# A change to a kernel

A Trainium2 kernel in Tile for eight cores. Each change is traced through the code before it is run; then its result is given, and at the end why.

## The inputs

From the reference program:

~~~python
kernel_name = 'mk_adaln_ffn_d1_seqx_r4_936328'
_drawn_inputs = setup_float32
def setup_float32(seed: int=0):
    np.random.seed(seed)
    _w = jnp.asarray
    def _rec_inputs():
        import jax
        import jax.numpy as jnp
        _rk = jax.random.key(0)
        x = -1.394e-06 + 0.9999 * jax.random.normal(jax.random.fold_in(_rk, 1), (16, 256, 512), jnp.float32)
        _lenS = 256 - jax.random.randint(jax.random.fold_in(_rk, 7), (16,), 0, max(1, 256 // 4) + 1, jnp.int32)
        _lenS2 = 256 - jax.random.randint(jax.random.fold_in(_rk, 8), (16,), 0, max(1, 256 // 4) + 1, jnp.int32)
        cond_2048 = -0.00499425 + 1.0058 * jax.random.normal(jax.random.fold_in(_rk, 11), (16, 512), jnp.float32)
        return (x, cond_2048)
    x, cond_2048 = _rec_inputs()
    def _L0_cond_setup():
        import jax, jax.numpy as jnp
        import numpy as np
        B, T, D = (16, 128, 512)
        key = jax.random.key(0)
        k0, k1, k2, k3 = jax.random.split(key, 4)
        scale = 1.0 / np.sqrt(D)
        return {'initial_state': jax.random.normal(k0, (B, D), jnp.float32), 'inputs': jax.random.normal(k1, (B, T, D), jnp.float32), 'W_ih': jax.random.normal(k2, (D, 3 * D), jnp.float32) * scale, 'W_hh': jax.random.normal(k3, (D, 3 * D), jnp.float32) * scale, 'b_ih': jnp.zeros((3 * D,), jnp.float32), 'b_hh': jnp.zeros((3 * D,), jnp.float32)}
    _L0_cond_all = _L0_cond_setup()
    _L0_cond_in = {k: v for k, v in _L0_cond_all.items() if k in ('W_ih', 'W_hh', 'b_ih', 'b_hh')}
    del _L0_cond_all
    def _L0_ffn_setup():
        import jax, jax.numpy as jnp
        import numpy as np
        TOP_K = 2
        key = jax.random.key(0)
        ks = jax.random.split(key, 5)
        B, T, D, E, H = (4, 512, 512, 8, 352)
        s = 1.0 / np.sqrt(D)
        sh = 1.0 / np.sqrt(H)
        return {'x': jax.random.normal(ks[0], (B, T, D), dtype=jnp.float32), 'Wg': jax.random.normal(ks[1], (E, D), dtype=jnp.float32) * s, 'W1': jax.random.normal(ks[2], (E, H, D), dtype=jnp.float32) * s, 'W2': jax.random.normal(ks[3], (E, H, D), dtype=jnp.float32) * s, 'W3': jax.random.normal(ks[4], (E, D, H), dtype=jnp.float32) * sh}
    _L0_ffn_all = _L0_ffn_setup()
    _L0_ffn_in = {k: v for k, v in _L0_ffn_all.items() if k in ('Wg', 'W1', 'W2', 'W3')}
    del _L0_ffn_all
    return {'x': x, 'cond_2048': cond_2048, 'L0_cond_W_ih': _L0_cond_in['W_ih'], 'L0_cond_W_hh': _L0_cond_in['W_hh'], 'L0_cond_b_ih': _L0_cond_in['b_ih'], 'L0_cond_b_hh': _L0_cond_in['b_hh'], 'L0_ffn_Wg': _L0_ffn_in['Wg'], 'L0_ffn_W1': _L0_ffn_in['W1'], 'L0_ffn_W2': _L0_ffn_in['W2'], 'L0_ffn_W3': _L0_ffn_in['W3']}
def setup_float32(seed=0):
    import zlib
    import numpy as np
    out = dict(_drawn_inputs(seed))
    spreads = {'L0_cond_b_ih': (0.0, 0.1), 'L0_cond_b_hh': (0.0, 0.323)}
    factors = {'cond_2048': 3.616}
    for name, (base, spread) in spreads.items():
        noise = np.random.default_rng([zlib.crc32(name.encode()), seed]).standard_normal(out[name].shape)
        drawn = base * np.exp(spread * noise) if base else spread * noise
        out[name] = jnp.asarray(drawn.astype(out[name].dtype))
    for name, factor in factors.items():
        out[name] = (out[name] * factor).astype(out[name].dtype)
    return out
def setup_inputs():
    return {k: jnp.asarray(v).astype(jnp.bfloat16) for k, v in setup_float32(0).items()}
~~~

## The kernel

This version passes the check below.

~~~python
import concourse.bass as bass
import concourse.tile as tile
from concourse import mybir
from concourse.libnrt import PhysicalAddress, get_dma_mask_from_physical, logical_to_physical_core_id
from concourse.masks import make_identity
ACT = mybir.ActivationFunctionType
OP = mybir.AluOpType
F32 = mybir.dt.float32
BF = mybir.dt.bfloat16
L = 8
C = 32
NB = 2
NC = NB * C
PASSES = 3
M = L // 2
PAD = 50
RING = 8
EA = 5
CAP = 256
TOL = 2.0 ** -14
def input_shard_spec():
    ax = ("core_a", "core_b", "hbm")
    return {"x": (ax, None, None), "cond_2048": (ax, None)}
def kernel(tc: tile.TileContext, ins: dict, outs: list) -> None:
    nc = tc.nc
    x, cond = ins["x"], ins["cond_2048"]
    wih, whh = ins["L0_cond_W_ih"], ins["L0_cond_W_hh"]
    bih, bhh = ins["L0_cond_b_ih"], ins["L0_cond_b_hh"]
    wg, w1, w2, w3 = ins["L0_ffn_Wg"], ins["L0_ffn_W1"], ins["L0_ffn_W2"], ins["L0_ffn_W3"]
    out = outs[0]
    NT = 24
    with tc.sbuf_pool(name="const", bufs=1) as cp, tc.sbuf_pool(name="work", bufs=2) as wp:
        w3g = tc.sbuf_pool(name="gru", bufs=1)
        w3p = w3g.__enter__()
        w3sg = tc.sbuf_pool(name="w3s", bufs=2)
        w3s = w3sg.__enter__()
        stage = cp.tile([128, 128], BF, name="stage")
        nc.vector.memset(stage[:], 0.0)
        nc.gpsimd.dma_start(out=stage[0:8, :], in_=cond[:, :].rearrange("b (k p) -> (b k) p", p=128))
        nc.gpsimd.dma_start(out=stage[8:20, :], in_=bih[:].rearrange("(m p) -> m p", p=128))
        nc.gpsimd.dma_start(out=stage[20:32, :], in_=bhh[:].rearrange("(m p) -> m p", p=128))
        nc.gpsimd.dma_start(out=stage[32:64, :], in_=wg[:, :].rearrange("e (k p) -> (e k) p", p=128))
        xt = w3p.tile([128, 4, 512], BF, name="xt")
        xf = x[:, :, :].rearrange("b t d -> (b t) d")
        for k in range(4):
            nc.sync.dma_start_transpose(out=xt[:, k, :], in_=xf[:, k * 128:(k + 1) * 128])
        wih_s = w3p.tile([128, 4, 1536], BF, name="wih_s")
        whh_s = w3p.tile([128, 4, 1536], BF, name="whh_s")
        last = None
        for k in range(4):
            nc.scalar.dma_start(out=wih_s[:, k, :], in_=wih[k * 128:(k + 1) * 128, :])
        for k in range(0, 4, 2):
            last = nc.scalar.dma_start(out=whh_s[:, k:k + 2, :], in_=whh[k * 128:(k + 2) * 128, :].rearrange("(k p) m -> p k m", p=128))
        def late(i):
            tc.add_manual_dep(i.ins, last.ins.name, mybir.DependencyInfo(mybir.DependencyClass.Sync, mybir.DependencyReason.DATA), reason="recurrent weights first")
        w1t = cp.tile([128, 4, 2848], BF, name="w1t")
        w2t = cp.tile([128, 4, 2848], BF, name="w2t")
        nc.gpsimd.memset(w1t[:, :, 2816:2848], 0.0)
        nc.gpsimd.memset(w2t[:, :, 2816:2848], 0.0)
        w3t = cp.tile([128, NT, 512], BF, name="w3t")
        w1f = w1[:, :, :].rearrange("e h d -> (e h) d")
        w2f = w2[:, :, :].rearrange("e h d -> (e h) d")
        w1f = w1[:, :, :].rearrange("e h d -> (e h) d")
        w2f = w2[:, :, :].rearrange("e h d -> (e h) d")
        for k in range(4):
            late(nc.sync.dma_start_transpose(out=w1t[:, k, 0:2816], in_=w1f[:, k * 128:(k + 1) * 128]))
            late(nc.sync.dma_start_transpose(out=w2t[:, k, 0:2816], in_=w2f[:, k * 128:(k + 1) * 128]))
        for k in range(4):
            t = w3s.tile([128, 8, 384], BF, name="w3n")
            nc.gpsimd.memset(t[:, :, 352:384], 0.0)
            late(nc.sync.dma_start(out=t[:, :, 0:352], in_=w3[:, k * 128:(k + 1) * 128, :].rearrange("e p h -> p e h")))
            late(nc.sync.dma_start_transpose(out=w3t[:, :, k * 128:(k + 1) * 128],
                                        in_=t[:].rearrange("p e h -> p (e h)")))
        xres = cp.tile([128, 4, 512], BF, name="xres")
        xv = x[:, :, :].rearrange("b (c l) d -> (b c) l d", l=L)
        for lo in range(2):
            late(nc.sync.dma_start(out=xres[lo * 64:(lo + 1) * 64, :, :], in_=xv[:, lo:L:2, :]))
        ident = cp.tile([128, 128], BF, name="ident")
        make_identity(nc, ident[:])
        ones = cp.tile([128, 1], BF, name="ones")
        nc.vector.memset(ones[:], 1.0)
        iota8 = cp.tile([128, 8], F32, name="iota8")
        nc.gpsimd.iota(iota8[:], pattern=[[1, 8]], base=0, channel_multiplier=0,
                       allow_small_or_imprecise_dtypes=True)
        iota8e = cp.tile([128, 8], F32, name="iota8e")
        nc.gpsimd.iota(iota8e[:], pattern=[[CAP, 8]], base=0, channel_multiplier=0,
                       allow_small_or_imprecise_dtypes=True)
        iotac = cp.tile([128, 128], BF, name="iotac")
        nc.gpsimd.iota(iotac[:], pattern=[[1, 128]], base=0, channel_multiplier=0,
                       allow_small_or_imprecise_dtypes=True)
        iota16 = cp.tile([128, 16], F32, name="iota16")
        nc.gpsimd.iota(iota16[:], pattern=[[1, 16]], base=0, channel_multiplier=0,
                       allow_small_or_imprecise_dtypes=True)
        tok2 = cp.tile([128, 2], F32, name="tok2")
        nc.gpsimd.iota(tok2[:], pattern=[[256, 2]], base=0, channel_multiplier=2,
                       allow_small_or_imprecise_dtypes=True)
        allone = cp.tile([128, 128], BF, name="allone")
        nc.gpsimd.memset(allone[:], 1.0)
        before = cp.tile([128, 128], BF, name="before")
        nc.gpsimd.affine_select(out=before[:], in_=allone[:], compare_op=OP.is_gt, fill=0.0, base=0,
                                pattern=[[1, 128]], channel_multiplier=-1)
        pcol = cp.tile([128, 8], F32, name="pcol")
        nc.gpsimd.memset(pcol[:], 1.0)
        nc.gpsimd.affine_select(out=pcol[:], in_=pcol[:], compare_op=OP.is_ge, fill=0.0, base=0,
                                pattern=[[-16, 8]], channel_multiplier=1)
        nc.gpsimd.affine_select(out=pcol[:], in_=pcol[:], compare_op=OP.is_ge, fill=0.0, base=15,
                                pattern=[[16, 8]], channel_multiplier=-1)
        mod16 = cp.tile([128, 8, 16], F32, name="mod16")
        prow = cp.tile([128, 8, 16], F32, name="prow")
        nc.gpsimd.iota(mod16[:], pattern=[[0, 8], [1, 16]], base=0, channel_multiplier=0,
                       allow_small_or_imprecise_dtypes=True)
        pmod = cp.tile([128, 1], F32, name="pmod")
        nc.gpsimd.iota(pmod[:], pattern=[[0, 1]], base=0, channel_multiplier=1,
                       allow_small_or_imprecise_dtypes=True)
        pdiv = cp.tile([128, 8], F32, name="pdiv")
        psum16 = cp.tile([128, 1], F32, name="psum16")
        nc.vector.tensor_tensor(out=pdiv[:], in0=pcol[:], in1=iota8[:], op=OP.mult)
        nc.vector.tensor_reduce(out=psum16[:], in_=pdiv[:], axis=mybir.AxisListType.X, op=OP.add)
        nc.vector.scalar_tensor_tensor(out=pmod[:], in0=psum16[:], scalar=-16.0, in1=pmod[:], op0=OP.mult, op1=OP.add)
        nc.vector.tensor_scalar(out=prow[:], in0=mod16[:], scalar1=pmod[:], scalar2=None, op0=OP.is_equal)
        rep16 = cp.tile([16, 128], BF, name="rep16")
        nc.vector.tensor_copy(out=rep16[:], in_=prow[0:16].rearrange("p a b -> p (a b)"))
        neg1 = cp.tile([128, 1], BF, name="neg1")
        nc.vector.memset(neg1[:], -1.0)
        hs4 = cp.tile([128, 512, 4], BF, name="hs4")
        hgr = [cp.tile([128, CAP + 1, 4], BF, name=f"hg{i}") for i in range(RING)]
        gidx = [cp.tile([128, 129], mybir.dt.uint16, name=f"gidx{i}") for i in range(2)]
        for t in gidx:
            nc.gpsimd.memset(t[:, 128:129], 0)
        pr = cp.tile([128, 2, 4], F32, name="pr")
        cidx = [cp.tile([128, 2, 2, 8], mybir.dt.uint16, name=f"cidx{i}") for i in range(3)]
        cnt = cp.tile([1, 16], mybir.dt.int32, name="cnt")
        mx = cp.tile([128, 4, 8], F32, name="mx")
        ix = cp.tile([128, 4, 8], mybir.dt.uint32, name="ix")
        s_all = [cp.tile([128, CAP], BF, name=f"s{i}") for i in range(3)]
        b_all = [cp.tile([128, CAP], BF, name=f"b{i}") for i in range(3)]
        for t in s_all + b_all:
            nc.gpsimd.memset(t[:], 0.0)
        parts = [(0, 0, 8), (1, 0, EA), (1, EA, 8)]
        yv = [cp.tile([128, 1 + CAP * (e1 - e0), 4], BF, name=f"yv{i}") for i, (_, e0, e1) in enumerate(parts)]
        for t in yv:
            nc.gpsimd.memset(t[:], 0.0)
        negid = cp.tile([128, 128], BF, name="negid")
        nc.vector.tensor_scalar(out=negid[:], in0=ident[:], scalar1=-1.0, scalar2=None, op0=OP.mult)
        fin = cp.tile([128, 4, NB, C], BF, name="fin")
        hsx = [cp.tile([128, 4, NB, 34], BF, name=f"hsx{i}") for i in range(2)]
        for i in range(2):
            nc.vector.memset(hsx[i][:], 0.0)
        ha = cp.tile([128, 2, L, NC], BF, name="ha")
        hb = cp.tile([128, 2, L, NC], BF, name="hb")
        hh = [ha, hb]
        warm0 = cp.tile([128, 1], BF, name="warm0")
        nc.scalar.activation(out=warm0[:], in_=ones[:], func=ACT.Sigmoid)
        brz = cp.tile([128, 12], F32, name="brz")
        bhn = cp.tile([128, 4, NC], BF, name="bhn")
        wgt = cp.tile([128, 4, 8], BF, name="wgt")
        gi = w3p.tile([128, 12, L, NC], BF, name="gi")
        pxg = tc.psum_pool(name="psx", bufs=1)
        px = pxg.__enter__()
        sm = px.tile([128, 512], F32, name="sm")
        lists = px.tile([128, 512], F32, name="lists")
        bank = [px.tile([128, 512], F32, name=f"bank{i}") for i in range(6)]
        for _ in range(PAD):
            nc.tensor.matmul(sm[0:1, 0:1], lhsT=ones[:], rhs=ones[:], start=True, stop=True, skip_group_check=True)
        def xl(k, l0, l1):
            return xt[:, k, :].rearrange("p (n l) -> p l n", l=L)[:, l0:l1, :]
        junk = w3p.tile([128, 512], BF, name="junk")
        nc.vector.memset(junk[:], 0.0)
        for _ in range(9):
            nc.tensor.matmul(sm[:], lhsT=junk[:, 0:128], rhs=junk[:], start=True, stop=True, skip_group_check=True)
        stp = bank[5][:, 0:64].bitcast(BF)
        nc.tensor.transpose(stp, stage[:], ident[:])
        nc.vector.tensor_copy(out=brz[:], in_=stp[:, 8:20])
        nc.vector.tensor_tensor(out=brz[:, 0:8], in0=brz[:, 0:8], in1=stp[:, 20:28], op=OP.add)
        for kt in range(4):
            nc.vector.tensor_copy(out=bhn[:, kt, :], in_=stp[:, 28 + kt:29 + kt].to_broadcast([128, NC]))
        nc.vector.tensor_copy(out=wgt[:], in_=stp[:, 32:64].rearrange("p (e k) -> p k e", k=4))
        for i in range(2):
            nc.vector.tensor_copy(out=hsx[i][:, :, :, 1], in_=stp[:, 0:8].rearrange("p (b k) -> p k b", k=4))
        held = [sm, lists, bank[0], bank[1], bank[2], bank[3], bank[4], bank[5]]
        def project(g, m, k, l0, l1, first=True):
            nc.tensor.matmul(g, lhsT=wih_s[:, k, m * 128:(m + 1) * 128], rhs=xl(k, l0, l1),
                             start=(k == 0 and first), stop=(k == 3), skip_group_check=True)
        def keep(g, m, l0, l1, dve):
            if dve:
                nc.vector.tensor_scalar(out=gi[:, m, l0:l1], in0=g, scalar1=brz[:, m:m + 1], scalar2=None, op0=OP.add)
            else:
                nc.scalar.activation(out=gi[:, m, l0:l1], in_=g, func=ACT.Identity, bias=brz[:, m:m + 1])
        def whole(m):
            return held[m][:].rearrange("p (l n) -> p l n", l=L)
        def half(t, i):
            return t[:, i * 256:(i + 1) * 256].rearrange("p (l n) -> p l n", l=M)
        def later(i):
            for k in range(4):
                project(half((sm, lists)[i // 2], i % 2), 8 + i, k, M, L, i % 2 == 0)
            yield
            keep(half((sm, lists)[i // 2], i % 2), 8 + i, M, L, False)
            yield
        with tc.manual_schedule(engines={mybir.EngineType.PE, mybir.EngineType.Activation, mybir.EngineType.DVE}):
            for k, m in [(k, m) for k in range(4) for m in range(8)]:
                if (k, m) != (0, 7):
                    if (k, m) == (1, 7):
                        project(whole(m), m, 0, 0, L)
                    project(whole(m), m, k, 0, L)
            for m in range(8):
                keep(whole(m), m, 0, L, m % 2)
            for i in range(4):
                g = half((sm, lists)[i // 2], i % 2)
                for k in range(4):
                    project(g, 8 + i, k, 0, M, i % 2 == 0)
                keep(g, 8 + i, 0, M, i % 2)
        def hs(k):
            return hh[k // 2][:, k % 2].rearrange("p l n -> p (l n)")
        gate = {(g, X): bank[i][:, 0:2 * NC].rearrange("p (m n) -> p m n", m=2)
                for i, (g, X) in enumerate((g, X) for g in "rnz" for X in range(2))}
        def score(j):
            cols = slice((j + 2) % 4 * 128, (j + 2) % 4 * 128 + 128)
            sc = sm[:, j * 8:(j + 1) * 8]
            for k in range(4):
                nc.tensor.matmul(sc, lhsT=hs(k)[:, cols], rhs=wgt[:, k, :], start=(k == 0), stop=(k == 3), skip_group_check=True)
            yield
            scs = wp.tile([128, 8], F32, name="scs")
            nc.vector.tensor_copy(out=scs[:], in_=sc)
            yield
            nc.vector.max(out=mx[:, j, :], in_=scs[:])
            yield
            nc.vector.max_index(out=ix[:, j, :], in_max=mx[:, j, :], in_values=scs[:])
            yield
        def spread(j, engs):
            for X in range(2):
                src = hh[X][:, :, (2 * j + M) % L:(2 * j + M) % L + 2, :].rearrange("p k l n -> p k (l n)")
                dst = hs4[:, j * 128:(j + 1) * 128, 2 * X:2 * X + 2].rearrange("p n k -> p k n")
                if engs[X] is nc.scalar:
                    nc.scalar.copy(out=dst, in_=src)
                else:
                    engs[X].tensor_copy(out=dst, in_=src)
        rt = {}
        oct_ = [cp.tile([128, 2, 2, 8], F32, name=f"oc{i}") for i in range(2)]
        oot_ = [cp.tile([128, 2, 8], BF, name=f"oo{i}") for i in range(2)]
        def gap(n):
            for _ in range(n):
                yield
        def route1(hf, ve):
            js = slice(2 * hf, 2 * hf + 2)
            ixf = wp.tile([128, 2, 2], F32, name="ixf")
            ve.tensor_copy(out=ixf[:], in_=ix[:, js, 0:2].rearrange("p j c -> p c j"))
            yield
            oc = oct_[hf]
            nc.vector.tensor_tensor(out=oc[:].rearrange("p c j e -> p (c j) e"),
                             in0=ixf[:].rearrange("p c j -> p (c j)").unsqueeze(2).to_broadcast([128, 4, 8]),
                             in1=iota8[:].unsqueeze(1).to_broadcast([128, 4, 8]), op=OP.is_equal)
            yield
            oo = oot_[hf]
            ve.tensor_tensor(out=oo[:], in0=oc[:, 0], in1=oc[:, 1], op=OP.add)
            rt[hf] = oc, oo
            yield
        def route2(hf, ve):
            js = slice(2 * hf, 2 * hf + 2)
            oc, oo = rt[hf]
            rp = sm[:, 32 + hf * 16:48 + hf * 16].rearrange("p (j e) -> p j e", e=8)
            nc.tensor.matmul(rp, lhsT=before[:], rhs=oo[:], start=True, stop=False, skip_group_check=True)
            nc.tensor.matmul(rp[:, 1, :], lhsT=allone[:], rhs=oo[:, 0, :], start=False, stop=True, skip_group_check=True)
            tot = sm[0:1, 64 + hf * 8:72 + hf * 8]
            for q in range(2):
                nc.tensor.matmul(tot, lhsT=ones[:], rhs=oo[:, q, :], start=(q == 0), stop=(q == 1), skip_group_check=True)
            yield
            at = wp.tile([128, 2, 8], F32, name="at")
            nc.vector.tensor_tensor(out=at[:], in0=rp, in1=iota8e[:].unsqueeze(1).to_broadcast([128, 2, 8]), op=OP.add)
            yield
            sl = wp.tile([128, 2, 2, 8], F32, name="sl")
            nc.vector.tensor_tensor(out=sl[:].rearrange("p c j e -> p c (j e)"), in0=oc[:].rearrange("p c j e -> p c (j e)"),
                             in1=at[:].rearrange("p j e -> p (j e)").unsqueeze(1).to_broadcast([128, 2, 16]), op=OP.mult)
            yield
            so = wp.tile([128, 2, 2], F32, name="so")
            nc.vector.tensor_reduce(out=so[:].rearrange("p j c -> p c j"), in_=sl[:], axis=mybir.AxisListType.X, op=OP.add)
            sof = so[:].rearrange("p j c -> p (j c)")
            yield
            hi0 = wp.tile([128, 4], F32, name="hi0")
            hi = wp.tile([128, 4], F32, name="hi")
            lo = wp.tile([128, 4], F32, name="lo")
            nc.vector.tensor_scalar(out=hi0[:], in0=sof, scalar1=1.0 / 16, scalar2=-15.0 / 32, op0=OP.mult, op1=OP.add)
            yield
            nc.vector.tensor_scalar(out=hi0[:], in0=hi0[:], scalar1=1.5 * 2.0 ** 23, scalar2=None, op0=OP.add)
            yield
            nc.vector.tensor_scalar(out=hi[:], in0=hi0[:], scalar1=-1.5 * 2.0 ** 23, scalar2=None, op0=OP.add)
            yield
            nc.vector.scalar_tensor_tensor(out=lo[:], in0=hi[:], scalar=-16.0, in1=sof, op0=OP.mult, op1=OP.add)
            rt[hf] = hi, lo, so, sof, tot
            yield
        def route2b(hf, ve):
            hi, lo, so, sof, tot = rt[hf]
            lh0 = wp.tile([128, 4, 16], F32, name="lh0")
            nc.vector.tensor_tensor(out=lh0[:], in0=lo[:].unsqueeze(2).to_broadcast([128, 4, 16]),
                                    in1=iota16[:].unsqueeze(1).to_broadcast([128, 4, 16]), op=OP.is_equal)
            yield
            lh = wp.tile([128, 4, 16], BF, name="lh")
            nc.vector.tensor_tensor(out=lh[:].rearrange("p (j c) s -> p j (c s)", c=2),
                                    in0=lh0[:].rearrange("p (j c) s -> p j (c s)", c=2),
                                    in1=tok2[:].unsqueeze(2).to_broadcast([128, 2, 32]), op=OP.mult)
            hh_ = wp.tile([128, 4, 128], BF, name="hh_")
            for q in range(4):
                yield
                nc.vector.tensor_scalar(out=hh_[:, q, :], in0=iotac[:], scalar1=hi[:, q:q + 1], scalar2=None, op0=OP.is_equal)
            yield
            nc.vector.tensor_scalar(out=cnt[:, hf * 8:hf * 8 + 8], in0=tot, scalar1=1.0, scalar2=None, op0=OP.max)
            rt[hf] = hi, lo, so, sof, lh, hh_
            yield
        def route3(hf, ve):
            js = slice(2 * hf, 2 * hf + 2)
            hi, lo, so, sof, lh, hh_ = rt[hf]
            yield from gap(3)
            g16 = lists[0:16, 256 + hf * 128:384 + hf * 128]
            for q in range(4):
                nc.tensor.matmul(g16, lhsT=lh[:, q, :], rhs=hh_[:, q, :], start=(q == 0), stop=(q == 3), skip_group_check=True)
            gb = wp.tile([16, 128], BF, name="gb")
            yield
            nc.scalar.copy(out=gb[:], in_=g16)
            yield from gap(2)
            gl = lists[:, hf * 128:hf * 128 + 128]
            nc.tensor.matmul(gl, lhsT=rep16[:], rhs=gb[:], start=True, stop=True, skip_group_check=True)
            yield from gap(2)
            nc.vector.tensor_copy(out=gidx[hf][:, 0:128], in_=gl)
            yield
        def route4(hf, ve):
            js = slice(2 * hf, 2 * hf + 2)
            hi, lo, so, sof, lh, hh_ = rt[hf]
            mine = [(w, e0, e1) for w, (h, e0, e1) in enumerate(parts) if h == hf]
            sbs = {}
            for w, e0, e1 in mine:
                yo = wp.tile([128, 4], F32, name="yo")
                ve.tensor_scalar(out=yo[:], in0=sof, scalar1=1.0 - CAP * e0, scalar2=None, op0=OP.add)
                if e1 - e0 < 8:
                    inside = wp.tile([128, 4], F32, name="inside")
                    nc.vector.tensor_scalar(out=inside[:], in0=sof, scalar1=CAP * (e0 or e1) - 0.5, scalar2=None,
                                            op0=OP.is_gt if e0 else OP.is_lt)
                    yield
                    ve.tensor_tensor(out=yo[:], in0=yo[:], in1=inside[:], op=OP.mult)
                yield
                sbs[w] = wp.tile([128, 4, 8], F32, name="sb")
                nc.vector.scalar_tensor_tensor(out=sbs[w][:], in0=yo[:].unsqueeze(2).to_broadcast([128, 4, 8]),
                                               scalar=2.0, in1=pcol[:].unsqueeze(1).to_broadcast([128, 4, 8]),
                                               op0=OP.mult, op1=OP.mult)
                yield
            yield from gap(4)
            for w, e0, e1 in mine:
                nc.tensor.matmul(sm[:, 80 + w * 32:112 + w * 32], lhsT=prow[:].rearrange("p a b -> p (a b)"),
                                 rhs=sbs[w][:].rearrange("p a b -> p (a b)"), start=True, stop=True, skip_group_check=True)
            yield from gap(2)
            for w, e0, e1 in mine:
                nc.vector.tensor_copy(out=cidx[w][:].rearrange("p j c s -> p (j c s)"), in_=sm[:, 80 + w * 32:112 + w * 32])
                yield
            yield
            dm = wp.tile([128, 2], F32, name="dm")
            ve.tensor_tensor(out=dm[:], in0=mx[:, js, 1], in1=mx[:, js, 0], op=OP.subtract)
            yield
            th = wp.tile([128, 2], F32, name="th")
            nc.scalar.activation(out=th[:], in_=dm[:], func=ACT.Tanh, scale=0.5)
            yield
            for c in range(2):
                ve.tensor_scalar(out=pr[:, c, js], in0=th[:], scalar1=c - 0.5, scalar2=0.5, op0=OP.mult, op1=OP.add)
        def run(parts_):
            for part in parts_:
                for _ in part:
                    pass
        def gather(i):
            hf, e = divmod(i, 8)
            nc.gpsimd.indirect_copy(out=hgr[i % RING][:].rearrange("p n k -> p (n k)").bitcast(F32).rearrange("p (n k) -> p n k", k=2),
                                    data=hs4[:, hf * 256:hf * 256 + 256, :].rearrange("p n k -> p (n k)").bitcast(F32).rearrange("p (n k) -> p n k", k=2),
                                    idxs=gidx[hf][:, e * 16:e * 16 + 17], i_know_this_is_slow=True)
        why = "a count of at most CAP tokens, at least one after the max with 1"
        pn = [nc.tensor.shape_register(i) for i in range(16)]
        pg = [nc.tensor.shape_register(16 + i) for i in range(16)]
        an = [nc.scalar.shape_register(i) for i in range(16)]
        a2 = [nc.scalar.shape_register(16 + i) for i in range(8)]
        ay = [nc.scalar.shape_register(24 + i) for i in range(8)]
        cv = {}
        def counts(hf):
            _, v = nc.values_load_multi_w_load_instructions(
                cnt[0:1, hf * 8:hf * 8 + 8], engines=[mybir.EngineType.PE, mybir.EngineType.Activation], min_val=1, max_val=CAP,
                skip_runtime_bounds_check_because=why)
            nc.tensor.move_shape(pn[hf * 8:hf * 8 + 4], [[(1, c)] for c in v[0:4]])
            nc.tensor.move_shape(pg[hf * 8:hf * 8 + 4], [[(4, c)] for c in v[0:4]])
            nc.tensor.move_shape(pn[hf * 8 + 4:hf * 8 + 8], [[(1, c)] for c in v[4:8]])
            nc.tensor.move_shape(pg[hf * 8 + 4:hf * 8 + 8], [[(4, c)] for c in v[4:8]])
            for q in range(0, 8, 4):
                nc.scalar.move_shape(an[hf * 8 + q:hf * 8 + q + 4], [[(1, c)] for c in v[q:q + 4]])
            cv[hf] = v
        def counts2(hf):
            v = cv[hf]
            for q in range(0, 8, 4):
                nc.scalar.move_shape(a2[q:q + 4], [[(1, c), (CAP, 2)] for c in v[q:q + 4]])
                nc.scalar.move_shape(ay[q:q + 4], [[(4, c), (1, 2)] for c in v[q:q + 4]])
        if True:
            def one_step(prev, cur, l, extra=None):
                with tc.manual_schedule(engines={mybir.EngineType.PE, mybir.EngineType.Activation, mybir.EngineType.DVE}):
                    step(prev, cur, l, extra)
            def step(prev, cur, l, extra):
                def hk(k):
                    if l == 0:
                        return prev[:, k, :, 1:33]
                    return hh[k // 2][:, k % 2, l - 1, :]
                def hold(X):
                    if l == 0:
                        return prev[:, 2 * X:2 * X + 2, :, 1:33]
                    return hh[X][:, :, l - 1, :].rearrange("p k (b c) -> p k b c", b=NB)
                def hnew(X):
                    if cur is fin:
                        return fin[:, 2 * X:2 * X + 2, :, :]
                    if l < L - 1:
                        return hh[X][:, :, l, :].rearrange("p k (b c) -> p k b c", b=NB)
                    return cur[:, 2 * X:2 * X + 2, :, 2:34]
                cell(hk, hold, hnew, lambda m: gi[:, m:m + 2, l, :], extra)
            def cell(hk, hold, hnew, gin, extra=None):
                ps = gate
                def inject(gname, X):
                    m0 = {"r": 0, "z": 4, "n": 8}[gname]
                    src = bhn[:, 2 * X:2 * X + 2, :] if gname == "n" else gin(m0 + 2 * X)
                    nc.tensor.matmul(ps[gname, X], lhsT=ident[:], rhs=src, start=True, stop=False, skip_group_check=True)
                def mm(gname, X, ks):
                    m0 = {"r": 0, "z": 4, "n": 8}[gname] + 2 * X
                    for mi in range(2):
                        for k in ks:
                            nc.tensor.matmul(ps[gname, X][:, mi, :],
                                             lhsT=whh_s[:, k, (m0 + mi) * 128:(m0 + mi + 1) * 128],
                                             rhs=hk(k), start=False, stop=False, skip_group_check=True)
                KA, KB, KK = (0, 1), (2, 3), (0, 1, 2, 3)
                inject("r", 0)
                inject("n", 0)
                inject("r", 1)
                inject("z", 1)
                inject("z", 0)
                mm("r", 1, KA)
                mm("r", 0, KA)
                mm("n", 0, KA)
                mm("z", 0, KA)
                mm("r", 0, KB)
                mm("z", 0, KB)
                mm("n", 0, KB)
                mm("r", 1, KB)
                inject("n", 1)
                mm("n", 1, KA)
                mm("n", 1, KB)
                mm("z", 1, KB)
                mm("z", 1, KA)
                if extra:
                    next(extra)
                T = {}
                for X in range(2):
                    for nm in ("r", "z", "zc", "u", "n", "v", "w"):
                        T[nm, X] = wp.tile([128, 2, NC], BF, name=f"{nm}{X}")
                def sig(g, X, scale=1.0, dst=None):
                    nc.scalar.activation(out=T[dst or g, X][:], in_=ps[g, X], func=ACT.Sigmoid, scale=scale)
                def tanh(X):
                    nc.scalar.activation(out=T["n", X][:], in_=T["u", X][:], func=ACT.Tanh)
                def f4(a):
                    return a.rearrange("p k (b c) -> p k b c", b=NB)
                def umul(X):
                    nc.vector.tensor_tensor(out=T["u", X][:], in0=ps["n", X], in1=T["r", X][:], op=OP.mult)
                def uadd(X):
                    nc.vector.tensor_tensor(out=T["u", X][:], in0=T["u", X][:], in1=gin(8 + 2 * X), op=OP.add)
                def vmul(X):
                    nc.vector.tensor_tensor(out=f4(T["v", X][:]), in0=f4(T["z", X][:]), in1=hold(X), op=OP.mult)
                def wmul(X):
                    nc.vector.tensor_tensor(out=T["w", X][:], in0=T["zc", X][:], in1=T["n", X][:], op=OP.mult)
                def hadd(X):
                    nc.vector.tensor_tensor(out=hnew(X), in0=f4(T["v", X][:]), in1=f4(T["w", X][:]), op=OP.add)
                sig("r", 0)
                sig("r", 1)
                sig("z", 0)
                sig("z", 0, -1.0, "zc")
                umul(0)
                uadd(0)
                umul(1)
                vmul(0)
                uadd(1)
                tanh(0)
                sig("z", 1)
                sig("z", 1, -1.0, "zc")
                tanh(1)
                if extra:
                    next(extra)
                wmul(0)
                hadd(0)
                vmul(1)
                wmul(1)
                hadd(1)
            def ends():
                for X in range(2):
                    nc.gpsimd.tensor_copy(out=hh[X][:, :, L - 1, :].rearrange("p k (b c) -> p k b c", b=NB),
                                          in_=hsx[0][:, 2 * X:2 * X + 2, :, 2:34])
            def differ(e0, e1, n):
                d = wp.tile([128, 4, NB, C], BF, name="d")
                d2 = wp.tile([128, 4, NB, C], BF, name="d2")
                q2 = wp.tile([128, 4, NB, C], BF, name="q2")
                chk = sm[0:1, 256:256 + n * NB].rearrange("p (b c) -> p b c", b=NB)
                for X in range(2):
                    ks = slice(2 * X, 2 * X + 2)
                    nc.vector.tensor_tensor(out=d[:, ks, :, 0:n], in0=e1(X), in1=e0(X), op=OP.subtract)
                    nc.vector.tensor_tensor(out=d2[:, ks, :, 0:n], in0=d[:, ks, :, 0:n], in1=d[:, ks, :, 0:n], op=OP.mult)
                    for k in range(2):
                        nc.scalar.activation(out=q2[:, 2 * X + k, :, 0:n], in_=e1(X)[:, k], func=ACT.Square, scale=TOL ** 0.5)
                for k in range(4):
                    nc.tensor.matmul(chk, lhsT=ones[:], rhs=d2[:, k, :, 0:n], start=(k == 0), stop=False, skip_group_check=True)
                    nc.tensor.matmul(chk, lhsT=neg1[:], rhs=q2[:, k, :, 0:n], start=False, stop=(k == 3), skip_group_check=True)
                def verdict():
                    cm = wp.tile([1, 1], F32, name="cm")
                    nc.vector.tensor_reduce(out=cm[:], in_=chk, axis=mybir.AxisListType.XY, op=OP.max)
                    nc.vector.tensor_scalar(out=ci[:], in0=cm[:], scalar1=0.0, scalar2=None, op0=OP.is_gt)
                return verdict
            warm = cp.tile([128, 1], F32, name="warm")
            nc.vector.memset(warm[:], 0.0)
            ci = cp.tile([1, 1], mybir.dt.int32, name="ci")
            for p in range(PASSES):
                for l in range(L):
                    one_step(hsx[(p + 1) % 2], hsx[p % 2], l, later(l) if p == 0 and l < 4 else None)
            spread(0, (nc.gpsimd, nc.gpsimd))
            ends()
            spread(1, (nc.gpsimd, nc.gpsimd))
            for l in range(M):
                if l == 0:
                    run([score(0)])
                if l == 1:
                    run([score(1), route1(0, nc.gpsimd)])
                if l == 2:
                    run([route2(0, nc.vector)])
                if l == 3:
                    run([route2b(0, nc.vector), score(2)])
                    spread(2, (nc.gpsimd, nc.gpsimd))
                one_step(hsx[0], fin if l == M - 1 else None, l)
            late3 = differ(lambda X: hh[X][:, :, M - 1, :].rearrange("p k (b c) -> p k b c", b=NB), lambda X: fin[:, 2 * X:2 * X + 2], C)
            for X in range(2):
                nc.vector.tensor_copy(out=hh[X][:, :, M - 1, :].rearrange("p k (b c) -> p k b c", b=NB), in_=fin[:, 2 * X:2 * X + 2])
            late3()
            run([route3(0, nc.vector)])
            for i in range(4):
                gather(i)
            counts(0)
            counts2(0)
            run([score(3)])
            spread(3, (nc.vector, nc.vector))
            run([route1(1, nc.vector), route4(0, nc.vector)])
            flag = nc.values_load(ci[:], min_val=0, max_val=1)
            with tc.If(flag > 0, preferred_fallthrough_block=False):
                st = hsx[1][:, :, :, 0:32]
                with tc.For_i(0, 2, 1) as rnd:
                    more = nc.values_load(ci[:], min_val=0, max_val=1)
                    with tc.For_i(0, more * (1 + rnd * (C - PASSES - 2)), 1):
                        nc.vector.tensor_copy(out=st, in_=hsx[0][:, :, :, 1:33])
                        with tc.For_i(0, L, 1) as l:
                            cell(lambda k: st[:, k], lambda X: st[:, 2 * X:2 * X + 2], lambda X: st[:, 2 * X:2 * X + 2],
                                 lambda m: gi[:, m:m + 2, bass.ds(l, 1), :].rearrange("p m l n -> p m (l n)"))
                            for X in range(2):
                                nc.vector.tensor_copy(out=hh[X][:, :, bass.ds(l, 1), :].rearrange("p k l (b c) -> p k (l b) c", b=NB),
                                                      in_=st[:, 2 * X:2 * X + 2])
                        differ(lambda X: hsx[0][:, 2 * X:2 * X + 2, :, 2:33], lambda X: st[:, 2 * X:2 * X + 2, :, 0:31], C - 1)()
                        nc.vector.tensor_copy(out=hsx[0][:, :, :, 2:34], in_=st)
                for j in range(4):
                    run([score(j)])
                    spread(j, (nc.gpsimd, nc.gpsimd))
                run([part(0, nc.vector) for part in (route1, route2, route2b, route3, route4)])
                run([route1(1, nc.vector)])
                for i in range(4):
                    gather(i)
                counts(0)
                counts2(0)
            with tc.high_priority():
                nc.scalar.activation(out=warm[:], in_=fin[:, 0, 0, 0:1], func=ACT.Silu)
        w3sg.__exit__(None, None, None)
        w3g.__exit__(None, None, None)
        evg = tc.sbuf_pool(name="moe", bufs=1, reuse_waits="tile")
        evp = evg.__enter__()
        wq = tc.sbuf_pool(name="moew", bufs=3, reuse_waits="tile")
        mp = wq.__enter__()
        every = [evp.tile([128, 8, 512], BF, name=f"every{j}") for j in range(4)]
        if True:
            ccg = tc.collective(replica_groups=[list(range(8))], shared_outs=[t[:] for t in every], sems=4)
            cc = ccg.__enter__()
            ov = out[:, :, :].rearrange("(r b) (c l) d -> (b c) r l d", r=8, l=L)
            def send(js):
                for arm in tc.SwitchCoreId([mybir.EngineType.Pool, mybir.EngineType.SP], n=256):
                    rank = arm.logical % 8
                    first = arm.logical - rank
                    phys = [logical_to_physical_core_id(first + r, arm.pa.node_id) for r in range(8)]
                    for j in js:
                        if rank:
                            to = PhysicalAddress.from_phys(phys[0])
                            cc.remote_dma(every[j][:, rank, :], every[j][:, 0, :], remote_sem=cc.sems[j], local_sem=None,
                                          pid=to.pnc, routing_id=to.rid,
                                          dma_engine_mask=get_dma_mask_from_physical(arm.pa.phys, phys[0]))
                        else:
                            if j == 0:
                                cc.wait_entry_barrier(synchronizes=[every[0][:]])
                            got = sum(bin(get_dma_mask_from_physical(p, phys[0])).count("1") for p in phys[1:])
                            cc.wait_inc(cc.sems[j], got, acquire=[every[j][:]])
                            for lo in range(2):
                                nc.sync.dma_start(out=ov[:, :, (2 * j + M) % L + lo, :], in_=every[j][lo * 64:(lo + 1) * 64, :, :])
            hg, gs = {}, {}
            abt = [t[:].rearrange("p (w n) -> p w n", w=2) for t in bank[0:3]]
            gyt = [t[:].rearrange("p (w n) -> p w n", w=2) for t in bank[3:6]]
            turnc = [0]
            def gy():
                turnc[0] += 1
                return gyt[turnc[0] % 3]
            def place(hf, e):
                w, e0 = [(w, e0) for w, (h, e0, e1) in enumerate(parts) if h == hf and e0 <= e < e1][0]
                return yv[w][:, 1 + (e - e0) * CAP:1 + (e - e0 + 1) * CAP]
            def up(i, viasb=()):
                hf, e = divmod(i, 8)
                gs[i] = mp.tile([128, 3, CAP], BF, name="gs")
                for t, h0 in enumerate((0, 128, 256)):
                    ab = abt[t]
                    for w, wt in enumerate((w1t, w2t)):
                        for k in range(4):
                            nc.tensor.matmul(ab[:, w, :].shape_from_register(pn[i]),
                                             lhsT=wt[:, k, e * 352 + h0:e * 352 + h0 + 128],
                                             rhs=hgr[i % RING][:, 0:CAP, k].shape_from_register(pg[i]),
                                             start=(k == 0), stop=(k == 3), skip_group_check=True)
                    st = s_all[t]
                    nc.scalar.activation(out=st[:, :].shape_from_register(an[i]),
                                         in_=ab[:, 0, :].shape_from_register(an[i]), func=ACT.Silu)
                    if t in viasb:
                        sb_ = b_all[t]
                        nc.scalar.activation(out=sb_[:, :].shape_from_register(an[i]),
                                             in_=ab[:, 1, :].shape_from_register(an[i]), func=ACT.Copy)
                        nc.vector.tensor_tensor(out=gs[i][:, t, :], in0=sb_[:, :], in1=st[:, :], op=OP.mult)
                    else:
                        nc.vector.tensor_tensor(out=gs[i][:, t, :], in0=ab[:, 1, :], in1=st[:, :], op=OP.mult)
                    between(i, t)
            def down(i):
                hf, e = divmod(i, 8)
                for m2 in range(2):
                    y = gy()
                    for mi in range(2):
                        m = 2 * m2 + mi
                        for t, h0 in enumerate((0, 128, 256)):
                            nc.tensor.matmul(y[:, mi, :].shape_from_register(pn[i]),
                                             lhsT=w3t[:, e * 3 + t, m * 128:(m + 1) * 128],
                                             rhs=gs[i][:, t, :].shape_from_register(pn[i]),
                                             start=(t == 0), stop=(t == 2), skip_group_check=True)
                    nc.scalar.activation(
                        out=place(hf, e)[:, :, 2 * m2:2 * m2 + 2].rearrange("p s k -> p k s").shape_from_register(ay[e]),
                        in_=y.shape_from_register(a2[e]), func=ACT.Copy)
            gts = {}
            def pick(w):
                gts[w] = mp.tile([128, 2, 2, 128, 4], BF, name="gt")
                nc.gpsimd.indirect_copy(out=gts[w][:].rearrange("p a c n k -> p (a c n) k").bitcast(F32),
                                        data=yv[w][:].bitcast(F32), idxs=cidx[w][:].rearrange("p j c s -> p (j c s)"),
                                        i_know_this_is_slow=True)
            def merge(j, w, a, b, dif, first=True):
                if first and dif:
                    nc.tensor.matmul(b[:], lhsT=ident[:], rhs=xres[:, (j + 2) % 4, :], start=True, stop=False, skip_group_check=True)
                for k in range(4):
                    blk = slice(k * 128, (k + 1) * 128)
                    y0, y1 = (gts[w][:, j % 2, c, :, k] for c in range(2))
                    if dif:
                        nc.tensor.matmul(a[:, blk], lhsT=y0, rhs=negid[:], start=first and k == 0, stop=False, skip_group_check=True)
                        nc.tensor.matmul(b[:, blk], lhsT=y0, rhs=ident[:], start=False, stop=False, skip_group_check=True)
                        nc.tensor.matmul(a[:, blk], lhsT=y1, rhs=ident[:], start=False, stop=False, skip_group_check=True)
                    else:
                        nc.tensor.matmul(a[:, blk], lhsT=y0, rhs=ident[:], start=first and k == 0, stop=False, skip_group_check=True)
                        nc.tensor.matmul(b[:, blk], lhsT=y1, rhs=ident[:], start=first and k == 0, stop=False, skip_group_check=True)
            def finish(j, a, b, how):
                o = every[j][:, 0, :]
                t0 = mp.tile([128, 512], BF, name="t0")
                t1 = mp.tile([128, 512], BF, name="t1")
                p0, p1 = pr[:, 0, j:j + 1], pr[:, 1, j:j + 1]
                if how == "sep":
                    nc.scalar.activation(out=t1[:], in_=b[:], func=ACT.Copy, scale=p1)
                    nc.vector.scalar_tensor_tensor(out=t0[:], in0=a[:], scalar=p0, in1=xres[:, (j + 2) % 4, :], op0=OP.mult, op1=OP.add)
                    nc.vector.tensor_tensor(out=o, in0=t0[:], in1=t1[:], op=OP.add)
                    return
                nc.scalar.copy(out=t0[:], in_=b[:])
                if how == "act":
                    nc.scalar.activation(out=t1[:], in_=a[:], func=ACT.Copy, scale=p1)
                    nc.vector.tensor_tensor(out=o, in0=t0[:], in1=t1[:], op=OP.add)
                else:
                    nc.vector.scalar_tensor_tensor(out=o, in0=a[:], scalar=p1, in1=t0[:], op0=OP.mult, op1=OP.add)
            todo = iter(())
            def chain(*gens):
                for g in gens:
                    yield from g
            def pop(n):
                for _ in range(n):
                    next(todo, None)
            def between(i, t):
                pop(pops.get(i, 0))
            pops = {0: 1, 1: 1, 2: 2, 3: 2, 4: 2, 5: 2, 6: 2, 7: 2, 8: 2, 9: 2, 10: 2, 11: 2}
            todo = chain(route2(1, nc.vector), route2b(1, nc.vector), route3(1, nc.vector), route4(1, nc.vector))
            for i in range(4, 8):
                gather(i)
            with tc.manual_schedule(engines={mybir.EngineType.PE, mybir.EngineType.Activation, mybir.EngineType.DVE}):
                for i in range(17):
                    if i < 16:
                        up(i, (0, 1, 2) if i < 5 else (2,))
                    if i >= 1:
                        down(i - 1)
                    if i == 5:
                        for q in range(8, 13):
                            gather(q)
                    if 5 < i < 9:
                        gather(i + 7)
                    if i == 6:
                        counts(1)
                    if i == 8:
                        counts2(1)
                    if i == 12:
                        for _ in todo:
                            pass
                    if i == 9:
                        pick(0)
                    if i in (12, 13):
                        merge(i - 12, 0, lists, sm, True)
                        finish(i - 12, lists, sm, "act")
                    if i == 13:
                        pick(1)
                    if i == 16:
                        merge(2, 1, lists, sm, False)
                        merge(3, 1, bank[0], bank[1], True)
            send((0, 1))
            pick(2)
            with tc.manual_schedule(engines={mybir.EngineType.PE, mybir.EngineType.Activation, mybir.EngineType.DVE}):
                merge(2, 2, lists, sm, False, False)
                merge(3, 2, bank[0], bank[1], True, False)
                finish(2, lists, sm, "sep")
                finish(3, bank[0], bank[1], "dif")
            send((2, 3))
            ccg.__exit__(None, None, None)
        pxg.__exit__(None, None, None)
        wq.__exit__(None, None, None)
        evg.__exit__(None, None, None)
~~~

## The check

Each version is built for the chip and then run in the instruction-level simulator with its race detector on. The run must end, and the outputs must be finite and agree with the reference within bounds. A version can fail by a data race, a semaphore race, a deadlock, NaN or inf, wrong values, a read of memory that it has not written, or a refusal by the build. The simulator fills memory that was never written with NaN and refuses most reads of bytes that still belong to an earlier tile. Tile gives a tile its slot at its first write; tiles of one tag take their slots in the order in which the code first writes them, while other ready work may be reordered; a deadlock over slots is found when the kernel is built.

## Change 1, to the kernel above

~~~diff
--- before.py
+++ after.py
@@ -34,8 +34,7 @@
         w3p = w3g.__enter__()
         w3sg = tc.sbuf_pool(name="w3s", bufs=2)
         w3s = w3sg.__enter__()
-        stage = cp.tile([128, 128], BF, name="stage")
-        nc.vector.memset(stage[:], 0.0)
+        stage = cp.tile([64, 128], BF, name="stage")
         nc.gpsimd.dma_start(out=stage[0:8, :], in_=cond[:, :].rearrange("b (k p) -> (b k) p", p=128))
         nc.gpsimd.dma_start(out=stage[8:20, :], in_=bih[:].rearrange("(m p) -> m p", p=128))
         nc.gpsimd.dma_start(out=stage[20:32, :], in_=bhh[:].rearrange("(m p) -> m p", p=128))
@@ -169,7 +168,7 @@
         for _ in range(9):
             nc.tensor.matmul(sm[:], lhsT=junk[:, 0:128], rhs=junk[:], start=True, stop=True, skip_group_check=True)
         stp = bank[5][:, 0:64].bitcast(BF)
-        nc.tensor.transpose(stp, stage[:], ident[:])
+        nc.tensor.transpose(stp, stage[:], ident[0:64, 0:64])
         nc.vector.tensor_copy(out=brz[:], in_=stp[:, 8:20])
         nc.vector.tensor_tensor(out=brz[:, 0:8], in0=brz[:, 0:8], in1=stp[:, 20:28], op=OP.add)
         for kt in range(4):
~~~

### Trace

1. The hunks in order.
   - Hunk 1: `stage` shrinks from [128, 128] to [64, 128] BF, and `nc.vector.memset(stage[:], 0.0)` goes. Pool `const`, bufs=1, name `stage`.
   - Hunk 2: the transpose into `stp` (bank[5], columns 0:64 fp32 viewed as BF) takes `ident[0:64, 0:64]` instead of `ident[:]`. Its input is now 64 partitions by 128 columns.

2. Who writes the bytes of `stage` that are read? The four DMAs cover `[0:8]`, `[8:20]`, `[20:32]` and `[32:64]`, each with all 128 columns. Sources: `cond` is sharded over 8 cores, 16/8 = 2 rows of 512, so (b k) = 2·4 = 8 rows of 128. `bih` has 1536 = 12·128, giving 12 rows; `bhh` the same; `wg` is 8·512, giving 32 rows. The sum is 8+12+12+32 = 64, with no gap. The removed memset therefore only mattered for rows 64 to 127, which no longer exist.

3. Waits that go with the memset: each DMA waited for it as a write after write. Now the DMAs have no earlier writer of `stage`, and their four row ranges are disjoint. The transpose reads `stage[:]` and depends on all four through Tile's tracking. `const` has bufs=1 and `stage` is its only tile of that name, so no slot is recycled. The first write is now a DMA, which can give the tile its slot just as well.

4. Shape of the transpose. `out = in.T @ identity`: `stage[:]` is the operand with K=64 partitions and 128 columns, and the identity is [64, 64]. The result is 128 partitions by 64 columns. The destination, however, is `stp = bank[5][:, 0:64].bitcast(BF)`: 64 fp32 columns are 256 bytes, thus 128 BF columns. Is `stp` still [128, 128] while the product is [128, 64]?

5. The hunk leaves the line defining `stp` unchanged, so the out operand has 128 free elements per partition. The moving operand supplies 64. In a matmul the N streamed columns equal the output columns: "one column of rhs per cycle" gives N outputs. With the data stationary and the identity moving, the product has N = 64 and M = 128. With the roles swapped, data moving and identity stationary, N = 128 and M = 64, which would not give a transpose under plain `lhsT.T @ rhs`. In either reading the correct result has [128, 64], and the destination has [128, 128].

6. Is there any reading in which [128, 128] fits? An input of 64 partitions and 128 columns has 8192 elements; the destination has 128·128 = 16384. No pairing of these counts is equal. Before the change, input [128, 128], identity [128, 128] and out [128, 128] all agreed. The other operands agree with each other: K=64 in `stage` matches K=64 in `ident[0:64, 0:64]`, both start at partition 0, both BF, and the output keeps the input dtype as a transpose must. Only `stp` is out of step.

7. What would happen if the builder let it through? Readers of `stp` use columns 0:8, 8:20, 20:28, 28:32 and 32:64, at most column 63. If the engine wrote only 64 columns, those would all be right: an even count, unit step, starting on a 4-byte boundary, so the pairs of 2-byte slots land at their own addresses. Columns 64 to 127 (fp32 columns 32 to 63 of bank[5]) would have no reader before `project(whole(7), ...)` begins a new group with `start=True`. So a builder without the size test would give a passing run. The Trainium skill does not say what the builder checks for a transpose's shapes; it states the arithmetic of the matmul, and an output pattern that promises twice the elements of the moving operand contradicts it.

8. Remaining uses of `stage`: none after the transpose. Remaining uses of `ident`: unchanged. `make_identity` writes all of it before, so the 64-square corner is a proper identity. `held[7]` is bank[5]; its (0, 7) product is still skipped and issued at (1, 7), after `stp` is read. Space shrinks or stays equal per partition: 256 bytes either way.

9. Weighing. Data coverage, ordering and PSUM reuse close by the lines above. The one open place is the out operand of 128 columns against a 64-column identity. That is a plain shape mismatch visible when the instruction is created, and it would be met before anything runs. The forecast is a refusal at build, with a pass as the alternative if the operand counts go unchecked.

Verdict before the run: the build refuses it (chance of passing: 14 in 100).

### Result

The version was refused by the build.

~~~text
AssertionError: matmul output free dimension mismatch: expected 64 (rhs free dimension), but got 128
~~~

## Trying a fix

Steps 4 and 5 of the trace found this fault. The 64 expected is the column count of `ident[0:64, 0:64]`, the moving operand; the 128 is `stp`, whose 64 fp32 columns become 128 under `bitcast(BF)`. A repair can give `stp` 64 BF columns, which is 32 fp32 columns of `bank[5]`.

~~~diff
--- before.py
+++ after.py
@@ -168,5 +168,5 @@
         for _ in range(9):
             nc.tensor.matmul(sm[:], lhsT=junk[:, 0:128], rhs=junk[:], start=True, stop=True, skip_group_check=True)
-        stp = bank[5][:, 0:64].bitcast(BF)
+        stp = bank[5][:, 0:32].bitcast(BF)
         nc.tensor.transpose(stp, stage[:], ident[0:64, 0:64])
         nc.vector.tensor_copy(out=brz[:], in_=stp[:, 8:20])
~~~

With 32 fp32 columns, `stp` is [128, 64] in BF, the product of 64 input partitions by 128 columns. Its readers end at column 63, and the four DMAs write all 64 rows of `stage`. The count is even and the run starts on a word boundary. The remaining risk is a further builder rule for a transpose with 64 input partitions, or an order that the removed memset supplied; both look small. Chance of passing: 92 in 100.

The patched version passed the check.

The run confirms that with `stp` at 32 fp32 columns the build accepts the transpose and the simulated outputs agree; the patched version was not run on a chip. The patch cures the fault and gives up nothing of the change: `stage` keeps 64 rows and the memset stays out. Slicing the transpose's destination to the first 64 BF columns, `stp[:, 0:64]`, would be another place to mend.

## Why change 1 failed

The rule that decides the case comes from the message: the output's free size must equal the rhs's. The Trainium skill's TensorE page supplies the formula behind it, `out = in.T @ identity`, in which the identity is the streamed operand. Before the change the identity was `ident[:]` with 128 columns, and the same `stp` line fitted.

On a chip. The build refuses this version, so no program exists and nothing reaches a chip.

The trace in hindsight. The forecast was right for the real cause. Steps 4 and 5 decided it. Recounted, the rows 8+12+12+32 = 64, the 256 bytes and the highest column 63 hold.

Step 8 holds too: `held[7]` is bank[5], and its (0, 7) product is skipped at its own place in the loop and issued by the extra `project(whole(m), m, 0, 0, L)` at (1, 7).

Step 7 left open whether the builder compares these sizes; the message settles that it does. The patched version's pass agrees with step 2: dropping the memset is sound once the four DMAs fill all 64 rows.

To carry over. When a transpose's input is cut to fewer partitions and its identity with it, recount the destination's columns in the output dtype after any bitcast; they must equal the identity's free size.
